# A change to a kernel

A Trainium2 kernel in raw Bass. Each change is traced through the code before it is run; then its result is given, and at the end why.

## The inputs

From the reference program:

~~~python
kernel_name = 'mk_xattn_ffn_d4_seqx_r8_7c3b1a'
~~~

The reference program's inputs, by name, type and shape:

~~~text
x: float32 [64, 64, 128]
ctx_1024: float32 [64, 64, 128]
itok_BxS2_0_2047: int32 [64, 64]
mask_Bx16xSxS2_ff0: float32 [64, 16, 64, 64]
mask_1x1xSxS2_ik1: int32 [1, 1, 64, 64]
L0_xattn_W_q: float32 [128, 256]
L0_xattn_W_k: float32 [128, 256]
L0_xattn_W_v: float32 [128, 128]
L0_xattn_W_o: float32 [128, 128]
L0_xattn_lambda_q1: float32 [16, 8]
L0_xattn_lambda_k1: float32 [16, 8]
L0_xattn_lambda_q2: float32 [16, 8]
L0_xattn_lambda_k2: float32 [16, 8]
L0_xattn_rms_scale: float32 [8]
L0_ffn_ln1_g: float32 [128]
L0_ffn_ln1_b: float32 [128]
L0_ffn_w1: float32 [512, 128]
L0_ffn_b1: float32 [512]
L0_ffn_ln2_g: float32 [512]
L0_ffn_ln2_b: float32 [512]
L0_ffn_w2: float32 [128, 512]
L0_ffn_b2: float32 [128]
L1_xattn_wq: float32 [128, 128]
L1_xattn_bq: float32 [128]
L1_xattn_wk: float32 [128, 128]
L1_xattn_bk: float32 [128]
L1_xattn_wv: float32 [128, 128]
L1_xattn_bv: float32 [128]
L1_xattn_wo: float32 [128, 128]
L1_xattn_bo: float32 [128]
L1_ffn_w_router: float32 [128, 8]
L1_ffn_w_up: float32 [7, 128, 512]
L1_ffn_w_gate: float32 [7, 128, 512]
L1_ffn_w_down: float32 [7, 512, 128]
L1_ffn_ws_up: float32 [128, 512]
L1_ffn_ws_gate: float32 [128, 512]
L1_ffn_ws_down: float32 [512, 128]
L2_xattn_Wq_w: float32 [128, 128]
L2_xattn_Wq_b: float32 [128]
L2_xattn_Wk_w: float32 [128, 128]
L2_xattn_Wk_b: float32 [128]
L2_xattn_Wv_w: float32 [128, 128]
L2_xattn_Wv_b: float32 [128]
L2_xattn_Wo_w: float32 [128, 128]
L2_xattn_Wo_b: float32 [128]
L2_ffn_Wr: float32 [128, 64]
L2_ffn_br: float32 [64]
L2_ffn_Wup: float32 [64, 128, 32]
L2_ffn_bup: float32 [64, 32]
L2_ffn_Wgate: float32 [64, 128, 32]
L2_ffn_bgate: float32 [64, 32]
L2_ffn_Wdown: float32 [64, 32, 128]
L2_ffn_bdown: float32 [64, 128]
L3_xattn_Wq: float32 [128, 128]
L3_xattn_bq: float32 [128]
L3_xattn_Wk: float32 [128, 128]
L3_xattn_bk: float32 [128]
L3_xattn_Wv: float32 [128, 128]
L3_xattn_bv: float32 [128]
L3_xattn_Wo: float32 [128, 128]
L3_xattn_bo: float32 [128]
L3_ffn_gate_w: float32 [64, 128]
L3_ffn_gate_bias: float32 [64]
L3_ffn_w_gate: float32 [64, 128, 64]
L3_ffn_w_up: float32 [64, 128, 64]
L3_ffn_w_down: float32 [64, 64, 128]
~~~

## The kernel

This version passes the check below. Parts that the changes do not touch are left out, as marked.

~~~python
from contextlib import ExitStack
import concourse.bass as bass
from concourse import mybir
ALU = mybir.AluOpType
ACT = mybir.ActivationFunctionType
AX = mybir.AxisListType
F32 = mybir.dt.float32
BF16 = mybir.dt.bfloat16
I32 = mybir.dt.int32
U32 = mybir.dt.uint32
P = 128
BATCH, SEQ, D = 64, 64, 128
TOK = BATCH * SEQ
NT = TOK // P
HEADS, DH = 16, 8
EPS = 1e-5
QK_SCALE = DH ** -0.5
MAGIC = 1.5 * 2.0 ** 23
class Memory:
    def __init__(self, nc, stack):
        self.nc, self.stack, self.part, self.sems = nc, stack, "", []
        sb = self.kept
        self.X = sb("X", [P, NT, D], F32)
        self.ctxT = sb("ctxT", [P, TOK], F32)
# ... lines 25 to 34 left out
    def kept(self, name, shape, dt):
        return self.stack.enter_context(self.nc.sbuf_tensor("kept_" + name, shape, dt))
    def sem(self, name):
        self.sems.append(self.nc.alloc_semaphore(name=f"{self.part}_{name}"))
        return self.sems[-1]
# ... lines 40 to 43 left out
class Chain:
    def __init__(self, eng, sem, base=0):
        self.eng, self.sem, self.base, self.n = eng, sem, base, 0
    def link(self, instruction):
        self.n += 1
        instruction.then_inc(self.sem, 1)
        self.eng.wait_ge(self.sem, self.base + self.n)
def wait_past(eng, sem, value):
    if not isinstance(value, int) or value > 0:
        eng.wait_ge(sem, value)
def in_pairs(eng, first, end, step):
    assert first % 2 == 0 and end % 2 == 0
    with eng.Fori(0, (end - first) // 2) as k:
        for u in range(2):
            step(2 * k + (first + u), u, k + first // 2)
def peeled(eng, end, step):
    step(0, 0, 0)
    step(1, 1, 0)
    in_pairs(eng, 2, end, step)
def pipelined(eng, units, stages, period=2):
    stages = [(lead, stage, *(more or (0,))) for lead, stage, *more in stages]
    leads = [lead for lead, _, _ in stages]
    first = -(-(period - min(leads)) // period) * period
    end = (units - max(leads)) // period * period
    def plain(start, stop):
        for s in range(start, stop):
            for lead, stage, beyond in stages:
                if 0 <= s + lead < units + beyond:
                    stage(s + lead, (s + lead) % period, (s + lead) // period)
    if first >= end:
        plain(-max(leads), units - min(leads))
        return
    plain(-max(leads), first)
    with eng.Fori(0, (end - first) // period) as k:
        for s in range(first, first + period):
            for lead, stage, _ in stages:
                stage(period * k + (s + lead), (s + lead) % period, k + (s + lead) // period)
    plain(end, units - min(leads))
def load_all(nc, m, t):
    m.part = "load"
    loaded, built = m.sem("loaded"), m.sem("built")
    with nc.Block() as block:
        @block.sync
        def _(sp):
            x = t["x"].rearrange("(b e) s d -> (e s) b d", e=P // SEQ)
            sp.dma_start(m.X[:, 0:NT // 2, :], x[:, 0:NT // 2, :]).then_inc(loaded, 16)
            sp.dma_start(m.ctxT[:, :], t["ctxT"]).then_inc(m.ctx_in, 16)
# ... lines 91 to 106 left out
def layer_norm(nc, m, part, to_xT=True, router=None, rows=None, also=None, measured=True):
    m.part = part
    with ExitStack() as own:
# ... lines 110 to 114 left out
        psT = own.enter_context(nc.psum_tensor(part + "psT", [P, 2, 512], F32))
# ... lines 116 to 126 left out
        with nc.Block() as block:
            @block.sync
            def _(sp):
# ... lines 130 to 133 left out
                if rows is not None:
# ... lines 135 to 137 left out
                    peeled(sp, groups, write)
# ... lines 139 to 141 left out
            def _(dve):
# ... lines 143 to 154 left out
                dve.tensor_scalar(var[:, :], var[:, :], 1.0 / D, EPS, ALU.mult, ALU.add)
# ... lines 156 to 161 left out
                def normalise(g, u, n):
# ... lines 163 to 182 left out
            def _(act):
# ... lines 184 to 187 left out
                def take(g, u, n):
                    act.wait_ge(hatT_ready, g + 1)
                    if router:
                        wait_past(act, hatT_copied, 2 * (g - 1))
                        act.activation(hatT[:, u, :], psT[:, u, :], ACT.Copy).then_inc(hatT_taken, 1)
                        return
                    act.activation(m.xT[:, bass.ds(512 * g, 512)], psT[:, u, :], ACT.Copy).then_inc(hatT_taken, 1)
                peeled(act, groups, take)
            @block.tensor
            def _(pe):
                if not to_xT:
                    return
                def turn(g, u, n):
# ... lines 201 to 220 left out
def attention_diff(nc, m, part, norm, wq, wk, wv, add_mask, lams, Oall):
# ... lines 222 to 226 left out
    with ExitStack() as own:
        def sb(name, shape, dt=F32):
            return own.enter_context(nc.sbuf_tensor(f"{part}_{name}", shape, dt))
        def pb(name, shape, dt=F32):
            return own.enter_context(nc.psum_tensor(f"{part}_{name}", shape, dt))
# ... lines 232 to 243 left out
        spare = sb("spare", [P, 1])
        loaded = m.sem("loaded")
# ... lines 246 to 267 left out
        with nc.Block() as block:
# ... lines 269 to 305 left out
            def _(pe):
# ... lines 307 to 334 left out
                def turn(i, s, n):
# ... lines 336 to 380 left out
            def _(dve):
# ... lines 382 to 412 left out
                def weigh_down(i, s, n):
# ... lines 414 to 421 left out
                    mine = Oall[:, bass.ds(tile_of(s, n), 1), 64 * (s % 2):64 * (s % 2) + 64].rearrange("p a (h d) -> p (a h) d", d=DH)
                    dve.tensor_tensor(mine, parts[:, :, 0, :], parts[:, :, 1, :], ALU.add).then_inc(o_ready, 1)
                run(dve, [(0, add_masks), (-2, weigh_down), (0, top)])
def attention_rows(nc, m, part, norm, wq, wo, bq, bv, bo, keys, values, keep_mask=None):
    m.part = part
    PAIRS = HEADS // 2
# ... lines 428 to 430 left out
    with ExitStack() as own:
        def sb(name, shape, dt=F32):
            return own.enter_context(nc.sbuf_tensor(f"{part}_{name}", shape, dt))
        def pb(name, shape, dt=F32):
            return own.enter_context(nc.psum_tensor(f"{part}_{name}", shape, dt))
        Wq, Wo = sb("Wq", [P, D]), sb("Wo", [P, D])
        bqc, bvc = sb("bq", [P, 1]), sb("bv", [P, 1])
        bvm, bias = sb("bvm", [P, P]), sb("bias", [P, D])
# ... lines 439 to 450 left out
        loaded = m.sem("loaded")
# ... lines 452 to 475 left out
        psY = pb("psY", [P, 512])
# ... lines 477 to 479 left out
        biased, km_ready, q_done, q_taken = (m.sem(n) for n in ("biased", "km_ready", "q_done", "q_taken"))
        scored, maxed, shifted, turned, exped = (m.sem(n) for n in ("scored", "maxed", "shifted", "turned", "exped"))
        summed, inverted, normed, o_turned, o_taken = (m.sem(n) for n in ("summed", "inverted", "normed", "o_turned", "o_taken"))
        y_ready, x_added = m.sem("y_ready"), m.sem("x_added")
        LOADS = 16 * (5 + (2 if keep_mask is not None else 0))
        run = lambda eng, stages: pipelined(eng, NT, stages, period=SLOTS)
        with nc.Block() as block:
# ... lines 487 to 497 left out
            def _(pool):
                pool.wait_ge(prepared, 2)
                def add_bias(i, s, n):
                    mine = m.X[:, bass.ds(i, 1), :].rearrange("p a d -> p (a d)")
# ... lines 502 to 509 left out
            def _(pe):
# ... lines 511 to 530 left out
                def turn(a):
# ... lines 532 to 559 left out
            def _(act):
# ... lines 561 to 565 left out
                def exponent(a):
                    def half(i, s, n):
                        act.wait_ge(turned, 2 * i + a + 1)
                        wait_past(act, summed, i)
                        act.activation(ET[:, 4 * a:4 * a + 4, :].rearrange("p r q -> p (r q)"), psT[:, :], ACT.Exp,
                                       scale=QK_SCALE).then_inc(exped, 1)
# ... lines 572 to 578 left out
            def _(dve):
# ... lines 580 to 615 left out
                def weigh_down(i, s, n):
# ... lines 617 to 620 left out
                    dve.tensor_tensor(On[:, :, :], O_[:, :, 0:DH], rs[:, :].unsqueeze(2).broadcast_to([P, HEADS, DH]), ALU.mult).then_inc(normed, 1)
                def residual(i, s, n):
                    dve.wait_ge(y_ready, i + 1)
                    dve.wait_ge(biased, i + 1)
                    mine = m.X[:, bass.ds(i, 1), :].rearrange("p a d -> p (a d)")
                    dve.tensor_tensor(mine, mine, psY[:, Y], ALU.add).then_inc(x_added, 1)
                def measure(i, s, n):
                    dve.wait_ge(x_added, i + 1)
                    dve.bn_stats(m.stats[:, bass.ds(i, 1), :].rearrange("p a w -> p (a w)"), m.X[:, bass.ds(i, 1), :].rearrange("p a d -> p (a d)"))
                run(dve, [(0, top), (0, shift(0)), (0, shift(1)), (-1, weigh_down), (-3, measure), (-2, residual)])
def differential_out(nc, m, part, Oall, wo, rms_scale):
# ... lines 632 to 634 left out
    with ExitStack() as own:
        def sb(name, shape, dt=F32):
            return own.enter_context(nc.sbuf_tensor(f"{part}_{name}", shape, dt))
# ... lines 638 to 641 left out
        psT = own.enter_context(nc.psum_tensor(part + "_psT", [P, 2, 512], F32))
        psY = own.enter_context(nc.psum_tensor(part + "_psY", [P, 2, 512], F32))
        loaded, chained, squared, ms_ready, rms_ready = (m.sem(n) for n in ("loaded", "chained", "squared", "ms_ready", "rms_ready"))
        normed, turned, ot_ready, y_ready, x_added = (m.sem(n) for n in ("normed", "turned", "ot_ready", "y_ready", "x_added"))
# ... lines 646 to 648 left out
        with nc.Block() as block:
# ... lines 650 to 654 left out
            def _(dve):
                chain = Chain(dve, chained)
                def norm(g):
                    wait_past(dve, turned, g - 1)
                    dve.tensor_tensor(On[:, g % 2, :].rearrange("p (a w) -> p a w", w=DH), tiles_of(Oall, g).rearrange("p (a w) -> p a w", w=DH),
                                      inv[:, g, :].unsqueeze(2).broadcast_to([P, W, DH]), ALU.mult).then_inc(normed, 1)
                def residual(g):
                    dve.wait_ge(y_ready, g + 1)
                    dve.tensor_tensor(tiles_of(m.X, g), tiles_of(m.X, g), psY[:, g % 2, :], ALU.add).then_inc(x_added, 1)
                def measure(g):
                    dve.wait_ge(x_added, g + 1)
# ... lines 666 to 669 left out
                for g in range(FOUR):
                    dve.wait_ge(squared, g + 1)
                    last = dve.tensor_reduce(ms[:, g, :], sq[:, g, :].rearrange("p (a w) -> p a w", w=DH), AX.X, ALU.add)
                    if g % (FOUR // 2) == FOUR // 2 - 1:
                        chain.link(last)
                        half = HALVES[g // (FOUR // 2)]
                        dve.tensor_scalar(ms[:, half, :], ms[:, half, :], 1.0 / DH, EPS, ALU.mult, ALU.add).then_inc(ms_ready, 1)
                for k, half in enumerate(HALVES):
                    dve.wait_ge(rms_ready, k + 1)
                    chain.link(dve.reciprocal(inv[:, half, :], rms[:, half, :]))
# ... lines 680 to 682 left out
                for g in range(2, FOUR):
                    residual(g - 2)
                    norm(g)
                    measure(g - 2)
                for g in (FOUR - 2, FOUR - 1):
                    residual(g)
                    measure(g)
            @block.scalar
            def _(act):
# ... lines 692 to 696 left out
                for g in range(FOUR):
                    act.wait_ge(turned, g + 1)
                    wait_past(act, y_ready, g - 1)
                    act.activation(OT[:, g % 2, :], psT[:, g % 2, :], ACT.Copy).then_inc(ot_ready, 1)
            @block.tensor
            def _(pe):
                pe.wait_ge(wo_scaled, 1)
                def turn(g):
# ... lines 705 to 709 left out
                def project(g):
                    pe.wait_ge(ot_ready, g + 1)
                    wait_past(pe, x_added, g - 1)
                    for j in range(4):
                        last = pe.matmul(psY[:, g % 2, P * j:P * j + P], OT[:, g % 2, P * j:P * j + P], Wo[:, :], start=True, stop=True)
                    last.then_inc(y_ready, 1)
                turn(0)
                for g in range(1, FOUR):
                    turn(g)
                    project(g - 1)
                project(FOUR - 1)
def norm_of_stats(dve, chain, stats, width, mean, var_eps, tmp):
# ... lines 722 to 725 left out
    dve.tensor_scalar(var_eps, var_eps, 1.0 / width, EPS, ALU.mult, ALU.add)
# ... lines 727 to 729 left out
def bit_ffn(nc, m, t, wks, wvs, bks, keys, values):
    m.part = "bit"
    C = HID0 // P
    G = NT // 4
    with ExitStack() as own:
        def sb(name, shape, dt=F32):
            return own.enter_context(nc.sbuf_tensor(f"bit_{name}", shape, dt))
        def pb(name, shape, dt=F32):
            return own.enter_context(nc.psum_tensor(f"bit_{name}", shape, dt))
# ... lines 739 to 742 left out
        wsum, wmean, winv = sb("wsum", [P, 2]), sb("wmean", [P, 2]), sb("winv", [P, 2])
        g1, b1n, b2 = sb("g1", [P, D]), sb("b1n", [P, D]), sb("b2", [P, D])
        b1, g2, b2n = sb("b1", [P, HID0]), sb("g2", [P, HID0]), sb("b2n", [P, HID0])
        R, tmp = sb("R", [P, NT]), sb("tmp", [P, NT])
        mean2, rstd2, shift2 = sb("mean2", [P, NT]), sb("rstd2", [P, NT]), sb("shift2", [P, NT])
        stats = sb("stats", [P, NT, 6])
        H = sb("H", [P, NT, HID0])
        xh, xq, xqT = sb("xh", [P, 2, 4, D]), sb("xq", [P, 2, 4 * D], BF16), sb("xqT", [P, 2, 4 * D], BF16)
# ... lines 751 to 762 stand in the diff
            sp.dma_start(w2[:, :], t["L0_ffn_w2"]).then_inc(loaded, 16)
            for dst, name in ((g1, "ln1_g"), (b1n, "ln1_b"), (b2, "b2"), (b1, "b1"), (g2, "ln2_g"), (b2n, "ln2_b")):
                sp.dma_start(dst[:, :], t["L0_ffn_" + name].partition_broadcast(P)).then_inc(loaded, 16)
            for l in range(LAYERS):
                sp.dma_start(kw[:, l, :], wks[l]).then_inc(loaded, 16)
                sp.dma_start(vw[:, l, :], wvs[l]).then_inc(loaded, 16)
                sp.dma_start(kb[:, l:l + 1], bks[l].rearrange("(p a) -> p a", a=1)).then_inc(loaded, 16)
        layer_norm(nc, m, "ln1", to_xT=False, also=loads)
        m.part = "bit"
        psT = pb("psT", [P, 2, 1024], BF16)
        psH = pb("psH", [P, 4, HID0])
        psY = pb("psY", [P, 2, 512])
        chained, wsum_ready, wtot_ready, wq_ready, wT_turned, wT_ready = (m.sem(n) for n in (
            "chained", "wsum_ready", "wtot_ready", "wq_ready", "wT_turned", "wT_ready"))
# ... lines 777 to 782 stand in the diff
        PAIRS = NT // 2
# ... lines 784 to 807 stand in the diff
                dve.wait_ge(loaded, LOADS)
                dve.tensor_reduce(wsum[:, 0:1], w1[:, :, :], AX.XY, ALU.add, apply_absolute_value=True)
                dve.tensor_reduce(wsum[:, 1:2], w2[:, :], AX.X, ALU.add, apply_absolute_value=True).then_inc(wsum_ready, 1)
                dve.wait_ge(r_out, 1)
                chain.link(dve.reciprocal(tmp[:, :], R[:, :]))
                chain.link(dve.tensor_tensor(R[:, :], m.rstd[:, :], tmp[:, :], ALU.mult))
                dve.wait_ge(wtot_ready, 1)
                chain.link(dve.tensor_scalar(wmean[:, :], psY[:, 0, 0:2], 1.0 / (HID0 * D), EPS, ALU.mult, ALU.max))
                chain.link(dve.reciprocal(winv[:, :], wmean[:, :]))
                dve.tensor_scalar(w1[:, :, :], w1[:, :, :], winv[:, 0:1], 1.0, ALU.mult, ALU.min)
                chain.link(dve.tensor_scalar(w2[:, :], w2[:, :], winv[:, 1:2], 1.0, ALU.mult, ALU.min))
                dve.tensor_scalar(w1[:, :, :], w1[:, :, :], -1.0, MAGIC, ALU.max, ALU.add)
                chain.link(dve.tensor_scalar(w2[:, :], w2[:, :], -1.0, MAGIC, ALU.max, ALU.add))
                dve.tensor_scalar(w1q[:, :, :], w1[:, :, :], MAGIC, None, ALU.subtract)
                dve.tensor_scalar(w2q[:, :], w2[:, :], MAGIC, None, ALU.subtract).then_inc(wq_ready, 1)
# ... lines 823 to 834 left out
                def quantise(g, u, n):
# ... lines 836 to 840 left out
                    c.link(dve.tensor_reduce(amax[:, :], x, AX.X, ALU.max, apply_absolute_value=True))
                    c.link(dve.tensor_scalar(amax[:, :], amax[:, :], EPS, 1.0 / 127.0, ALU.max, ALU.mult))
                    dve.tensor_scalar(undo[:, u, :], amax[:, :], wmean[:, 0:1], None, ALU.mult)
                    c.link(dve.reciprocal(scale[:, :], amax[:, :]))
                    for j in range(4):
                        last = dve.tensor_scalar(xh[:, u, j, :], xh[:, u, j, :], scale[:, j:j + 1], 127.0, ALU.mult, ALU.min)
                    c.link(last)
                    c.link(dve.tensor_scalar(x, x, -128.0, MAGIC, ALU.max, ALU.add))
                    assert c.n == A_LINKS
                    dve.tensor_scalar(xq[:, u, :], x.rearrange("p j d -> p (j d)"), MAGIC, None, ALU.subtract).then_inc(xq_ready, 1)
                def bias(g, u, n):
                    for j in range(4):
                        i = 4 * g + j
                        dve.wait_ge(up_ready, i + 1)
                        dve.scalar_tensor_tensor(H[:, bass.ds(i, 1), :].rearrange("p a h -> p (a h)"), psH[:, j, :], undo[:, u, j:j + 1], b1[:, :],
                                                 ALU.mult, ALU.add).then_inc(biased, 1)
                def measure(g, u, n):
                    dve.wait_ge(gelued, 4 * g + 4)
                    for j in range(4):
# ... lines 860 to 899 stand in the diff
                pool.wait_ge(cleared, 1)
                for j in range(2):
                    ones_at = VS[:, :, :, j, :].rearrange("p u i (r w) -> p (u i) r w", w=2 * DH + 2)[:, :, :, j * (DH + 1) + DH:j * (DH + 1) + DH + 1]
                    pool.memset(ones_at, 1.0).then_inc(cleared, 1)
                def affine_x(g, u, n):
                    row = lambda v: v[:, :].unsqueeze(1).broadcast_to([P, 4, D])
                    pool.wait_ge(xn_ready, g + 1)
# ... lines 907 to 912 stand in the diff
                    pool.wait_ge(n_ready, k + 1)
                    pool.tensor_tensor(hn[:, s, :, :], hn[:, s, :, :], row(g2), ALU.mult).then_inc(affined, 1)
                    pool.wait_ge(affined, 2 * k + 1)
                    pool.tensor_tensor(hn[:, s, :, :], hn[:, s, :, :], row(b2n), ALU.add).then_inc(affined, 1)
                pipelined(pool, PAIRS, [(0, affine)], period=4)
            @block.scalar
            def _(act):
                act.wait_ge(r_in, 1)
                act.activation(R[:, :], tmp[:, :], ACT.Sqrt).then_inc(r_out, 1)
                def take(g, u, n):
# ... lines 923 to 935 stand in the diff
                def normalise(k, s, n):
                    wait_past(act, hq_ready, k - 3)
                    for j in range(2):
# ... lines 939 to 966 stand in the diff
                pe.matmul(psY[:, 0, 0:2], ones[:, :], wsum[:, :], start=True, stop=True).then_inc(wtot_ready, 1)
                pe.wait_ge(wq_ready, 1)
                for c in range(C):
                    pe.transpose(psT[:, 0, c * P:c * P + P], w1q[:, c, :], m.identb[:, :])
                for c in range(C):
                    last = pe.transpose(psT[:, 1, c * P:c * P + P], w2q[:, c * P:c * P + P], m.identb[:, :])
                last.then_inc(wT_turned, 1)
                pe.wait_ge(wT_ready, 1)
                def turn(g, u, n):
                    pe.wait_ge(xq_ready, g + 1)
                    wait_past(pe, xqT_ready, g - 1)
                    for j in range(4):
                        last = pe.transpose(psT[:, u, j * D:j * D + D], xq[:, u, j * D:j * D + D], m.identb[:, :])
                    last.then_inc(xq_turned, 1)
                def up(g, u, n):
                    pe.wait_ge(xqT_ready, g + 1)
# ... lines 983 to 989 stand in the diff
                    for c in range(2 * C):
                        last = pe.transpose(psT[:, s % 2, c * P:c * P + P], hq[:, s % 2, c * P:c * P + P], m.identb[:, :])
# ... lines 992 to 1014 stand in the diff
def expert_ffn(nc, m, t):
    C, G = HID1 // P, NT // 4
    EARLY = 5
    xs = nc.dram_tensor("ex_xs", (BLOCKS * P, D), F32, kind="Internal").ap()
    ys = nc.dram_tensor("ex_ys", (BLOCKS * P, D), F32, kind="Internal").ap()
    with ExitStack() as own:
        def sb(name, shape, dt=F32):
            return own.enter_context(nc.sbuf_tensor(f"ex_{name}", shape, dt))
        def pb(name, shape, dt=F32):
            return own.enter_context(nc.psum_tensor(f"ex_{name}", shape, dt))
# ... lines 1025 to 1040 left out
        S = sb("S", [P, NT, D])
        idx = sb("idx", [P, 4], I32)
        row = sb("row", [P, 4, D])
        out = sb("out", [P, 4, D])
        GT, hT = sb("GT", [P, 2, P]), sb("hT", [P, 2, 512])
        zero, spare = sb("zero", [P, D]), sb("spare", [P, 1])
        loaded, w_loaded = m.sem("loaded"), m.sem("w_loaded")
# ... lines 1048 to 1056 left out
        psU, psG, psH = pb("psU", [P, 2, 512]), pb("psG", [P, 2, 512]), pb("psH", [P, 2, 512])
        psX, psY = pb("psX", [P, 512]), pb("psY", [P, 512])
# ... lines 1059 to 1069 left out
        def shared_down(pe, q, c, g, half):
# ... lines 1071 to 1073 left out
            for j in range(4):
                last = pe.matmul(psH[:, half, j * D:j * D + D], h[:, c % 2, j * P:j * P + P], wd[:, EXP1 - 1, c, :],
# ... lines 1076 to 1081 left out
        def shared_take(act, g, half):
            act.wait_ge(down_done, C * g + C)
            act.activation(S[:, bass.ds(4 * g, 4), :].rearrange("p j d -> p (j d)"), psH[:, half, :], ACT.Copy).then_inc(s_written, 1)
        def shared_product(eng, q, u, up=psU):
            eng.wait_ge(gated, q + 1)
            wait_past(eng, down_done, q - 1)
            eng.tensor_tensor(h[:, u, :], up[:, u, :], sg[:, u, :], ALU.mult).then_inc(h_ready, 1)
        ON_POOL = 4
        UNITS = EARLY * C
        with nc.Block() as block:
# ... lines 1092 to 1100 left out
            def _(pool):
# ... lines 1102 to 1106 left out
                def scatter(i, s, n):
                    pool.wait_ge(given, i + 1)
                    wait_past(pool, carried, i)
                    pool.tensor_tensor(spare[:, :], zero[:, 0:1], zero[:, 0:1], ALU.add).then_inc(carried, 1)
                    pool.indirect_dma_start(xs, bass.IndirectOffsetOnAxis(ap=idx[:, s:s + 1], axis=0), row[:, s, :], None).then_inc(scattered[s], 16)
# ... lines 1112 to 1115 left out
            def _(act):
                act.wait_ge(shifted, 1)
                act.activation(prob[:, :, :], prob[:, :, :], ACT.Exp).then_inc(exped, 1)
                def silu(q, s, n):
                    if isinstance(q, int) and q < ON_POOL:
                        act.wait_ge(up_ready, q + 1)
                        wait_past(act, h_ready, q - 1)
                        act.activation(upc[:, s % 2, :], psU[:, s % 2, :], ACT.Copy).then_inc(up_taken, 1)
                    shared_silu(act, q, s % 2)
                def take(q, s, n):
# ... lines 1126 to 1129 left out
            def _(pe):
                def up(q, s, n):
                    shared_up(pe, q, s % C, 2 * n + s // C)
                def down(q, s, n):
                    shared_down(pe, q, s % C, 2 * n + s // C, s // C)
                pe.wait_ge(w_loaded, 48)
                for q in range(UNITS):
# ... lines 1137 to 1139 left out
                    if q == 2:
# ... lines 1141 to 1144 left out
                        pe.matmul(psY[:, 0:EXP1], onesb[:, :], incb[:, :, NT - 1], start=True, stop=True).then_inc(counted, 1)
# ... lines 1146 to 1210 left out
        with nc.Block() as block:
# ... lines 1212 to 1223 left out
            def _(pe):
                def turn(b, s, n):
# ... lines 1226 to 1230 left out
                def up(b, s, n):
# ... lines 1232 to 1236 left out
                def turn_h(b, s, n):
# ... lines 1238 to 1242 left out
                def down(b, s, n):
# ... lines 1244 to 1267 left out
            def _(dve):
# ... lines 1269 to 1272 left out
                def take_h(b, s, n):
# ... lines 1274 to 1278 left out
        asked, gathered, carried, combined, x_added = m.sem("asked"), [m.sem(f"gathered{s}") for s in range(4)], *(
            m.sem(n) for n in ("carried", "combined", "x_added"))
        LATE = range(UNITS, G * C)
        with nc.Block() as block:
# ... lines 1283 to 1306 left out
            def _(dve):
# ... lines 1308 to 1313 left out
                def combine(i, s, n):
                    dve.wait_ge(gathered[s % 4], 16 * (2 * n + s // 4) + 16)
                    dve.wait_ge(s_written, 2 * n + s // 4 + 1)
                    mine = S[:, bass.ds(i, 1), :].rearrange("p a d -> p (a d)")
                    dve.scalar_tensor_tensor(mine, row[:, s % 4, :], weight[:, bass.ds(i, 1)], mine, ALU.mult, ALU.add).then_inc(combined, 1)
                def residual(i, s, n):
                    dve.wait_ge(combined, i + 1)
                    mine = m.X[:, bass.ds(i, 1), :]
# ... lines 1322 to 1351 left out
        last = dve.tensor_tensor(o[:, :, way, :, 1 - way, :], a, b, ALU.min)
    return last
def grouped_ffn(nc, m, t):
    C = EXP2 * HID2 // P
    EC = EXP2 // C
    with ExitStack() as own:
        def sb(name, shape, dt=F32, on=own):
            return on.enter_context(nc.sbuf_tensor(f"gr_{name}", shape, dt))
        def pb(name, shape, dt=F32, on=own):
            return on.enter_context(nc.psum_tensor(f"gr_{name}", shape, dt))
# ... lines 1362 to 1377 left out
        with ExitStack() as routing:
            S = sb("S", [P, NT, EXP2], on=routing)
# ... lines 1380 to 1393 left out
            loaded = m.sem("loaded")
# ... lines 1395 to 1420 left out
            with nc.Block() as block:
# ... lines 1422 to 1438 left out
                def _(act):
# ... lines 1440 to 1445 left out
                    def take_group(turn):
                        for j in range(CHUNKS * TILES):
# ... lines 1448 to 1452 left out
                            bias = bu[:, c:c + 1] if is_up else bg[:, c:c + 1]
# ... lines 1454 to 1585 left out
        with ExitStack() as second:
# ... lines 1587 to 1594 left out
            psY, psN = pb("psY", [P, 4, D], on=second), pb("psN", [P, 4], on=second)
            r, one = sb("r", [P, 4], on=second), sb("one", [EXP2, 1], on=second)
            chained, part_ready, fs_in, parts_in = (m.sem(n) for n in ("chained", "part_ready", "fs_in", "parts_in"))
            staged, up_ready, pooled, gated, h_ready, down_done, x_added = (m.sem(n) for n in (
# ... lines 1599 to 1610 left out
            with nc.Block() as block:
# ... lines 1612 to 1623 left out
                def _(pool):
                    def product(q, s, g):
                        if s % 4 == 3:
                            return
                        first = 2 * (s % 4)
# ... lines 1629 to 1635 left out
                def _(dve):
# ... lines 1637 to 1670 left out
                    def residual(q, s, g):
# ... lines 1672 to 1685 left out
                def _(pe):
                    def up(q, s, g):
# ... lines 1688 to 1696 left out
                    def down(q, s, g):
# ... lines 1698 to 1721 left out
def capacity_ffn(nc, m, t):
# ... lines 1723 to 1726 left out
    with ExitStack() as own:
        def sb(name, shape, dt=F32, on=own):
            return on.enter_context(nc.sbuf_tensor(f"cap_{name}", shape, dt))
        def pb(name, shape, dt=F32, on=own):
            return on.enter_context(nc.psum_tensor(f"cap_{name}", shape, dt))
# ... lines 1732 to 1735 left out
        with ExitStack() as first:
# ... lines 1737 to 1740 left out
            bias = sb("bias", [P, EXP3], on=first)
# ... lines 1742 to 1879 left out
        with ExitStack() as second:
# ... lines 1881 to 1888 left out
            psQ, psT, psU, psY = (pb(n, [P, 2, 512], on=second) for n in ("psQ", "psT", "psU", "psY"))
# ... lines 1890 to 1894 left out
            with nc.Block() as block:
# ... lines 1896 to 1948 left out
                def _(act):
                    def take(e, s, n):
# ... lines 1951 to 1963 left out
                def _(pe):
# ... lines 1965 to 1969 left out
                    def turn(e, s, n):
# ... lines 1971 to 1973 left out
                    def up(e, s, n):
# ... lines 1975 to 1979 left out
                    def down(e, s, n):
# ... lines 1981 to 1985 left out
        with ExitStack() as third:
            PARTS = 4
            S = sb("sums", [P, ACCS, NT, D], on=third)
            in_ = [m.sem(f"in{q}") for q in range(PARTS)]
            x_added, stored = m.sem("x_added"), m.sem("stored")
            tiles = [slice(NT // PARTS * q, NT // PARTS * (q + 1)) for q in range(PARTS)]
            with nc.Block() as block:
# ... lines 1993 to 1999 left out
                def _(dve):
                    for q in range(PARTS):
                        dve.wait_ge(in_[q], 16 * ACCS)
                        for n in range(ACCS):
                            if n:
                                dve.wait_ge(x_added, ACCS * q + n)
                            mine = m.X[:, tiles[q], :]
# ... lines 2007 to 2013 left out
def program(nc, t):
    with ExitStack() as stack:
# ... lines 2016 to 2024 left out
        keys = nc.dram_tensor("kv_keys", (len(wks), P, TOK), F32, kind="Internal").ap()
        values = nc.dram_tensor("kv_values", (NT, len(wvs), P, 2 * HEADS * (DH + 1)), F32, kind="Internal").ap()
# ... lines 2027 to 2081 left out
~~~

## The check

Each version is built for the chip and then run in the instruction-level simulator with its race detector on. The run must end, and the outputs must be finite and agree with the reference within bounds. A version can fail by a data race, a semaphore race, a deadlock, NaN or inf, wrong values, a read of memory that it has not written, or a refusal by the build. The simulator fills memory that was never written with NaN and refuses most reads of bytes that still belong to an earlier tile.

## Change 1, to the kernel above

~~~diff
--- before.py
+++ after.py
@@ -751,12 +751,12 @@
         amax, scale, undo = sb("amax", [P, 4]), sb("scale", [P, 4]), sb("undo", [P, 2, 4])
         hn = sb("hn", [P, 4, 2, HID0])
         hq, hqT = sb("hq", [P, 2, 2 * HID0], BF16), sb("hqT", [P, 2, 2 * HID0], BF16)
-        top2, scale2, undo2, minus = sb("top2", [P, 2]), sb("scale2", [P, 2]), sb("undo2", [P, 4, 2]), sb("minus", [P, 1])
-        y = sb("y", [P, 2, D])
+        scale2, undo2 = sb("scale2", [P, 2, 2]), sb("undo2", [P, 4, 2])
+        plus, minus, spare = sb("plus", [P, 1]), sb("minus", [P, 1]), sb("spare", [P, 1])
         LAYERS, VW = len(wks), 2 * HEADS // 2 * (DH + 1)
         kw, vw, kb = sb("kw", [P, LAYERS, D]), sb("vw", [P, LAYERS, D]), sb("kb", [P, LAYERS])
-        KS = sb("KS", [P, 2, LAYERS, 2 * P])
-        VS = sb("VS", [P, 2, 2 * LAYERS, 2, VW])
+        KS = hn[:, 0:LAYERS, :, :].rearrange("p l u w -> p u l w")
+        VS = sb("VS", [P, 2, 4 * LAYERS, 2, VW])
         loaded = m.sem("loaded")
         def loads(sp):
             sp.dma_start(w1[:, :, :], t["L0_ffn_w1"].rearrange("(c p) d -> p c d", p=P)).then_inc(loaded, 16)
@@ -777,6 +777,9 @@
         r_in, r_out = m.sem("r_in"), m.sem("r_out")
         xq_ready, xq_turned, xqT_ready, up_ready, biased, gelued = (m.sem(n) for n in (
             "xq_ready", "xq_turned", "xqT_ready", "up_ready", "biased", "gelued"))
+        scale2_ready, scaled2, b2_added = m.sem("scale2_ready"), m.sem("scaled2"), m.sem("b2_added")
+        h_int = psH[:, 0:2, :]
+        top2, limit2 = psH[:, 2, 0:2], psH[:, 2, 2:4]
         n_ready, hq_ready, hq_turned, hqT_ready, down_ready, x_added = (m.sem(n) for n in (
             "n_ready", "hq_ready", "hq_turned", "hqT_ready", "down_ready", "x_added"))
         affined, rounded, xn_ready, x_affined = m.sem("affined"), m.sem("rounded"), m.sem("xn_ready"), m.sem("x_affined")
@@ -784,24 +787,24 @@
         LOADS = 16 * (8 + 3 * LAYERS)
         cleared, projected, kv_taken = m.sem("cleared"), m.sem("projected"), m.sem("kv_taken")
         kv_out = [m.sem(f"kv_out{u}") for u in range(2)]
-        keys_at = lambda l: psH[:, l // 2, 2 * P * (l % 2):2 * P * (l % 2) + 2 * P]
+        JOBS = LAYERS + 4
         with nc.Block() as block:
             @block.sync
             def _(sp):
-                def write_kv(k, s, n):
-                    u = s % 2
-                    sp.wait_ge(kv_taken, k + 1)
-                    sp.dma_start(keys[:, :, bass.ds(2 * P * k, 2 * P)].rearrange("l p w -> p l w"), KS[:, u, :, :]).then_inc(kv_out[u], 16)
+                def write_kv(g, u, n):
+                    sp.wait_ge(kv_taken, JOBS * (g + 1))
+                    sp.dma_start(keys[:, :, bass.ds(4 * P * g, 4 * P)].rearrange("l p w -> p l w"), KS[:, u, :, :]).then_inc(kv_out[u], 16)
                     for b in range(2):
-                        dst = values[bass.ds(2 * k, 2), :, :, b * VW:b * VW + VW].rearrange("i l (t k) w -> k (i l) t w", t=2)
+                        dst = values[bass.ds(4 * g, 4), :, :, b * VW:b * VW + VW].rearrange("i l (t k) w -> k (i l) t w", t=2)
                         sp.dma_start(dst, VS[64 * b:64 * b + 64, u, :, :, :]).then_inc(kv_out[u], 16)
-                pipelined(sp, PAIRS, [(0, write_kv)], period=4)
+                peeled(sp, G, write_kv)
                 for u in range(2):
-                    sp.wait_ge(kv_out[u], 48 * PAIRS // 2)
+                    sp.wait_ge(kv_out[u], 48 * G // 2)
             @block.vector
             def _(dve):
                 chain = Chain(dve, chained)
                 dve.memset(ones[:, :], 1.0)
+                dve.memset(plus[:, :], MAGIC)
                 dve.memset(minus[:, :], -MAGIC)
                 chain.link(dve.tensor_tensor(tmp[:, :], m.rstd[:, :], m.rstd[:, :], ALU.mult))
                 dve.tensor_scalar(tmp[:, :], tmp[:, :], -EPS, 1.0 + EPS, ALU.mult, ALU.add).then_inc(r_in, 1)
@@ -860,40 +863,36 @@
                         dve.bn_stats(stats[:, 4 * g + j, :], H[:, 4 * g + j, :])
                 pipelined(dve, G, [(1, quantise), (2, normalise_x), (0, bias), (-1, measure)])
                 c = Chain(dve, chained, before + A_LINKS * G)
-                c.link(dve.memset(y[:, 0, 0:1], 0.0))
+                c.link(dve.memset(spare[:, :], 0.0))
                 norm_of_stats(dve, c, stats, HID0, mean2[:, :], R[:, :], tmp[:, :]).then_inc(r_in, 1)
                 dve.wait_ge(r_out, 2)
                 c.link(dve.reciprocal(rstd2[:, :], tmp[:, :]))
                 c.link(dve.scalar_tensor_tensor(shift2[:, :], mean2[:, :], -1.0, rstd2[:, :], ALU.mult, ALU.mult))
-                dve.memset(y[:, 0, 0:1], 0.0).then_inc(r_in, 1)
+                dve.memset(spare[:, :], 0.0).then_inc(r_in, 1)
                 before_b = c.base + c.n
-                B_LINKS = 5
-                def quantise_h(k, s, n):
+                B_LINKS = 2
+                def find_scale_h(k, s, n):
                     dve.wait_ge(affined, 2 * k + 2)
-                    wait_past(dve, rounded, k)
                     c = Chain(dve, chained, before_b + B_LINKS * k)
-                    h = hn[:, s, :, :]
-                    c.link(dve.tensor_reduce(top2[:, :], h, AX.X, ALU.max, apply_absolute_value=True))
-                    c.link(dve.tensor_scalar(top2[:, :], top2[:, :], EPS, 1.0 / 127.0, ALU.max, ALU.mult))
-                    dve.tensor_scalar(undo2[:, s, :], top2[:, :], wmean[:, 1:2], None, ALU.mult)
-                    c.link(dve.reciprocal(scale2[:, :], top2[:, :]))
-                    c.link(dve.tensor_scalar(hn[:, s, 0, :], hn[:, s, 0, :], scale2[:, 0:1], 127.0, ALU.mult, ALU.min))
-                    c.link(dve.tensor_scalar(hn[:, s, 1, :], hn[:, s, 1, :], scale2[:, 1:2], 127.0, ALU.mult, ALU.min))
-                    dve.tensor_scalar(h, h, -128.0, MAGIC, ALU.max, ALU.add).then_inc(rounded, 1)
+                    c.link(dve.tensor_reduce(top2, hn[:, s, :, :], AX.X, ALU.max, apply_absolute_value=True))
+                    c.link(dve.tensor_scalar(limit2, top2, EPS, 1.0 / 127.0, ALU.max, ALU.mult))
+                    dve.tensor_scalar(undo2[:, s, :], limit2, wmean[:, 1:2], None, ALU.mult)
+                    dve.reciprocal(scale2[:, s % 2, :], limit2).then_inc(scale2_ready, 1)
+                def clip_h(k, s, n):
+                    dve.wait_ge(scaled2, k + 1)
+                    dve.tensor_scalar(h_int, h_int, MAGIC + 127.0, MAGIC - 128.0, ALU.min, ALU.max).then_inc(rounded, 1)
                 def residual(k, s, n):
                     dve.wait_ge(down_ready, k + 1)
-                    wait_past(dve, x_added, 2 * k)
                     for j in range(2):
-                        last = dve.scalar_tensor_tensor(y[:, j, :], psY[:, s % 2, j * D:j * D + D], undo2[:, s, j:j + 1], b2[:, :], ALU.mult, ALU.add)
+                        mine = m.X[:, bass.ds(2 * k + j, 1), :].rearrange("p a d -> p (a d)")
+                        last = dve.scalar_tensor_tensor(mine, psY[:, s % 2, j * D:j * D + D], undo2[:, s, j:j + 1], mine, ALU.mult, ALU.add)
                     last.then_inc(x_added, 1)
-                    dve.wait_ge(x_added, 2 * k + 1)
-                    tiles = m.X[:, bass.ds(2 * k, 2), :]
-                    dve.tensor_tensor(tiles, tiles, y[:, :, :], ALU.add).then_inc(x_added, 1)
                 def measure_x(k, s, n):
-                    dve.wait_ge(x_added, 2 * k + 2)
+                    dve.wait_ge(x_added, k + 1)
                     for j in range(2):
                         dve.bn_stats(m.stats[:, 2 * k + j, :], m.X[:, 2 * k + j, :])
-                pipelined(dve, PAIRS, [(-2, residual), (0, quantise_h), (-3, measure_x)], period=4)
+                dve.wait_ge(b2_added, G)
+                pipelined(dve, PAIRS, [(0, find_scale_h), (-2, residual), (-3, measure_x), (0, clip_h)], period=4)
             @block.gpsimd
             def _(pool):
                 pool.memset(VS[:, :, :, :, :].rearrange("p u i t w -> p (u i t w)"), 0.0).then_inc(cleared, 1)
@@ -907,6 +906,8 @@
                     pool.tensor_tensor(xh[:, u, :, :], xh[:, u, :, :], row(g1), ALU.mult).then_inc(x_affined, 1)
                     pool.wait_ge(x_affined, 2 * g + 1)
                     pool.tensor_tensor(xh[:, u, :, :], xh[:, u, :, :], row(b1n), ALU.add).then_inc(x_affined, 1)
+                    tiles = m.X[:, bass.ds(4 * g, 4), :]
+                    pool.tensor_tensor(tiles, tiles, row(b2), ALU.add).then_inc(b2_added, 1)
                 peeled(pool, G, affine_x)
                 def affine(k, s, n):
                     row = lambda v: v[:, :].unsqueeze(1).broadcast_to([P, 2, HID0])
@@ -923,13 +924,34 @@
                     act.wait_ge(xq_turned, g + 1)
                     wait_past(act, up_ready, 4 * (g - 1))
                     act.activation(xqT[:, u, :], psT[:, u, 0:4 * D], ACT.Copy).then_inc(xqT_ready, 1)
+                def take_kv(g, u, n, q):
+                    act.wait_ge(projected, JOBS * g + q + 1)
+                    if q == 0:
+                        wait_past(act, kv_out[u], 48 * n)
+                    bank = (u + q) % 2
+                    if q < LAYERS:
+                        act.activation(KS[:, u, q, :], psY[:, bank, :], ACT.Identity, bias=kb[:, q:q + 1]).then_inc(kv_taken, 1)
+                        return
+                    i = q - LAYERS
+                    v = psY[:, bank, 0:LAYERS * D].rearrange("p (l r j d) -> p l r j d", l=LAYERS, j=2, d=DH)
+                    for j in range(2):
+                        mine = VS[:, u, LAYERS * i:LAYERS * i + LAYERS, j, :].rearrange("p l (r w) -> p l r w", w=2 * DH + 2)
+                        last = act.activation(mine[:, :, :, j * (DH + 1):j * (DH + 1) + DH], v[:, :, :, j, :], ACT.Copy)
+                    last.then_inc(kv_taken, 1)
+                def take_first(g, u, n):
+                    for q in range(JOBS - 3):
+                        take_kv(g, u, n, q)
                 def gelu(g, u, n):
                     for j in range(4):
                         i = 4 * g + j
                         act.wait_ge(biased, i + 1)
                         act.activation(H[:, i, :], H[:, i, :], ACT.Gelu).then_inc(gelued, 1)
+                        if j < 3:
+                            take_kv(g, u, n, JOBS - 3 + j)
                 act.wait_ge(wT_ready, 1)
-                pipelined(act, G, [(1, take), (0, gelu)])
+                act.wait_ge(cleared, 3)
+                act.wait_ge(loaded, LOADS)
+                pipelined(act, G, [(0, take_first), (1, take), (0, gelu)])
                 act.wait_ge(r_in, 2)
                 act.activation(tmp[:, :], R[:, :], ACT.Sqrt).then_inc(r_out, 1)
                 act.wait_ge(r_in, 3)
@@ -939,28 +961,23 @@
                         last = act.activation(hn[:, s, j, :], H[:, bass.ds(2 * k + j, 1), :].rearrange("p a h -> p (a h)"), ACT.Identity,
                                               bias=shift2[:, bass.ds(2 * k + j, 1)], scale=rstd2[:, bass.ds(2 * k + j, 1)])
                     last.then_inc(n_ready, 1)
+                def to_scale_h(k, s, n):
+                    act.wait_ge(scale2_ready, k + 1)
+                    wait_past(act, hq_ready, k)
+                    for j in range(2):
+                        last = act.activation(psH[:, j, :], hn[:, s, j, :], ACT.Identity, bias=plus[:, 0:1], scale=scale2[:, s % 2, j:j + 1])
+                    last.then_inc(scaled2, 1)
                 def to_integers(k, s, n):
                     act.wait_ge(rounded, k + 1)
                     wait_past(act, hq_turned, k - 1)
-                    act.activation(hq[:, s % 2, :], hn[:, s, :, :].rearrange("p j h -> p (j h)"), ACT.Identity, bias=minus[:, 0:1]).then_inc(hq_ready, 1)
+                    act.activation(hq[:, s % 2, :], h_int.rearrange("p j h -> p (j h)"), ACT.Identity, bias=minus[:, 0:1]).then_inc(hq_ready, 1)
                 def take_h(k, s, n):
                     act.wait_ge(hq_turned, k + 1)
                     wait_past(act, down_ready, k - 1)
                     act.activation(hqT[:, s % 2, :], psT[:, s % 2, :], ACT.Copy).then_inc(hqT_ready, 1)
-                def take_kv(k, s, n):
-                    u = s % 2
-                    act.wait_ge(projected, k + 1)
-                    wait_past(act, kv_out[u], 48 * (2 * n + s // 2))
-                    for l in range(LAYERS):
-                        act.activation(KS[:, u, l, :], keys_at(l), ACT.Identity, bias=kb[:, l:l + 1])
-                    for i in range(2):
-                        v = psH[:, 2 + i, 0:LAYERS * D].rearrange("p (l r j d) -> p l r j d", l=LAYERS, j=2, d=DH)
-                        for j in range(2):
-                            mine = VS[:, u, LAYERS * i:LAYERS * i + LAYERS, j, :].rearrange("p l (r w) -> p l r w", w=2 * DH + 2)
-                            last = act.activation(mine[:, :, :, j * (DH + 1):j * (DH + 1) + DH], v[:, :, :, j, :], ACT.Copy)
-                    last.then_inc(kv_taken, 1)
-                act.wait_ge(cleared, 3)
-                pipelined(act, PAIRS, [(-1, take_h), (2, normalise), (0, to_integers), (0, take_kv)], period=4)
+                for u in range(2):
+                    act.wait_ge(kv_out[u], 48 * G // 2)
+                pipelined(act, PAIRS, [(0, to_scale_h), (-1, take_h), (2, normalise), (0, to_integers)], period=4)
             @block.tensor
             def _(pe):
                 pe.wait_ge(wsum_ready, 1)
@@ -983,7 +1000,19 @@
                     for j in range(4):
                         wait_past(pe, biased, 4 * g + (j - 3))
                         pe.matmul(psH[:, j, :], xqT[:, u, j * D:j * D + D], w1T[:, :], start=True, stop=True).then_inc(up_ready, 1)
-                pipelined(pe, G, [(0, up), (1, turn)])
+                def project_kv(first, end):
+                    def jobs(g, u, n):
+                        for q in range(first, end):
+                            wait_past(pe, kv_taken, JOBS * g + q - 1)
+                            bank = (u + q) % 2
+                            if q < LAYERS:
+                                pe.matmul(psY[:, bank, :], kw[:, q, :], m.ctxT[:, bass.ds(4 * P * g, 4 * P)], start=True, stop=True).then_inc(projected, 1)
+                            else:
+                                pe.matmul(psY[:, bank, 0:LAYERS * D], m.ctxT[:, bass.ds(P * (4 * g + (q - LAYERS)), P)],
+                                          vw[:, :, :].rearrange("p l d -> p (l d)"), start=True, stop=True).then_inc(projected, 1)
+                    return jobs
+                pe.wait_ge(loaded, LOADS)
+                pipelined(pe, G, [(0, up), (0, project_kv(0, JOBS - 3)), (1, turn), (0, project_kv(JOBS - 3, JOBS))])
                 def turn_h(k, s, n):
                     pe.wait_ge(hq_ready, k + 1)
                     wait_past(pe, hqT_ready, k - 1)
@@ -992,23 +1021,14 @@
                     last.then_inc(hq_turned, 1)
                 def down(k, s, n):
                     pe.wait_ge(hqT_ready, k + 1)
-                    wait_past(pe, x_added, 2 * (k - 1))
+                    wait_past(pe, x_added, k - 1)
                     for j in range(2):
                         for c in range(C):
                             last = pe.matmul(psY[:, s % 2, j * D:j * D + D], hqT[:, s % 2, (j * C + c) * P:(j * C + c) * P + P], w2T[:, c, :],
                                              start=(c == 0), stop=(c == C - 1))
                     last.then_inc(down_ready, 1)
-                def project_kv(k, s, n):
-                    wait_past(pe, kv_taken, k)
-                    for l in range(LAYERS):
-                        pe.matmul(keys_at(l), kw[:, l, :], m.ctxT[:, bass.ds(2 * P * k, 2 * P)], start=True, stop=True)
-                    for i in range(2):
-                        last = pe.matmul(psH[:, 2 + i, 0:LAYERS * D], m.ctxT[:, bass.ds(P * (2 * k + i), P)],
-                                         vw[:, :, :].rearrange("p l d -> p (l d)"), start=True, stop=True)
-                    last.then_inc(projected, 1)
-                pe.wait_ge(loaded, LOADS)
-                pe.wait_ge(biased, NT)
-                pipelined(pe, PAIRS, [(-1, down), (0, turn_h), (1, project_kv)], period=4)
+                pe.wait_ge(kv_taken, JOBS * G)
+                pipelined(pe, PAIRS, [(-1, down), (0, turn_h)], period=4)
 HID1, EXP1 = 512, 8
 TOP1_SCALE = 2.0
 BLOCKS = (TOK + EXP1 * (P - 1)) // P
~~~

### Trace

1. The hunks in order.
- Buffers: `top2`, `y` and `KS` leave SBUF. `scale2` becomes [P,2,2], `plus` and `spare` are new, `KS` is a view of `hn`, and `VS` doubles.
- Names: semaphores `scale2_ready`, `scaled2`, `b2_added`; `h_int` = psH banks 0-1; `top2`/`limit2` in psH bank 2.
- SP: `write_kv` per group of four tiles; `JOBS = LAYERS + 4`.
- DVE: `plus` memset; `quantise_h` split into `find_scale_h` and `clip_h`; `residual` works in place on `m.X`; `B_LINKS` 2.
- Pool: adds `b2` to `m.X`.
- ACT: `take_kv` moves to phase one; new `to_scale_h`.
- PE: `project_kv` moves to phase one on psY; `down` waits on `x_added` k-1.

2. Sizes. `psT` has 1024 bf16 per bank and `hqT` takes 2*HID0 of it, so HID0 = 512, C = 4. NT = 32, G = 8, PAIRS = 16. PSUM: psT 2, psH 4, psY 2 = 8 banks, unchanged. `wks` is set in left-out lines. The old `psH[:, 2 + i, 0:LAYERS * D]` bounds LAYERS at 4. Four FFNs are printed, and `attention_diff` takes its own `wk, wv`. It is the kind of attention that can run before this layer-0 FFN produces keys, which leaves three later layers: LAYERS = 3, JOBS = 7 (inferred).

3. Does bank parity hold between groups? Job number J = 7g + q, `bank = (u + q) % 2`, u = g % 2. Since 7 is odd, the bank equals J % 2. PE waits `kv_taken` for J-1, so jobs 0..J-2 are taken, including the previous user of the bank. g=0 q=6: bank 0, waits 5. g=1 q=0: J=7, bank 1, waits 6; job 5 was on bank 1 and is taken. g=7 q=6: J=55, bank 1, waits 54. An even JOBS would put a group's last job and the next q=0 in one bank with one take outstanding; this closes only with an odd JOBS, here 7 from the inferred LAYERS = 3.

4. Is psY free before job 0? Its earlier use is `wsum`'s product, read by the linked `wmean`. DVE raises `wq_ready` later and PE waits on that before the weight transposes. Free.

5. `KS[:, u, q, :]` is `hn[:, q, u, :]`, 512 floats, matching `psY[:, bank, :]`. Who else writes `hn`? Only `normalise` and pool `affine`. ACT waits both `kv_out[u]` for 48*8//2 = 192 before the phase-two pipeline. Each u gets four groups of three DMAs, 4*48 = 192, so every store has finished reading.

6. Reuse in phase one: g=2, u=0, n=1 waits `kv_out[0]` 48; g=6, n=3 waits 144. SP issues group g only after `kv_taken` 7(g+1), which follows ACT's wait on the previous store of that half. No two groups of one semaphore are in flight together, and only multiples of 48 are waited for. `VS` has 4*LAYERS = 12 rows per half, filled by i = 0..3; the store names `values[4g..4g+3]` in the same i, l order. Ones and zeros precede through `cleared` 3.

7. Deadlock in phase one? PE: turn(0); up(0), jobs 0-3, turn(1), jobs 4-6. ACT: take(0); jobs 0-3, take(1), then gelu with jobs 4, 5, 6 after j = 0, 1, 2. Job 3 needs `kv_taken` 2, supplied inside `take_first`. ACT take(1) needs turn(1), which needs DVE quantise(1), placed before bias(0) and free of gelu. Job 6 needs 5 taken: ACT job 4 follows gelu 0, needing `biased` 1, from up(0), already issued. Group 1's job 0 needs 6: job 5 in gelu(0). s=2: take_first(2) needs SP's store of group 0, which needs 7 taken. The last trip has no turn(8) or take(8). It moves.

8. Pool's `b2` add writes X tiles 4g..4g+3 after `xn_ready` g+1. Is X still read? The body of `normalise_x` is left out; its semaphore is the one saying `xh` of that group is finished. `b2` itself was loaded before DVE passed LOADS, ahead of `xn_ready`. DVE waits `b2_added` 8 before any residual. Each add increments by one, so 8 means all.

9. Chain counts: `find_scale_h` links twice, B_LINKS = 2; base for k=15 is before_b + 30. `undo2` is unlinked, but `reciprocal` follows it on the same queue and carries `scale2_ready`. The residual's `down_ready` descends from that through `scaled2`, `rounded`, `hq_ready`, `hq_turned`, `hqT_ready`.

10. Operand legality. The Trainium skill's PSUM page lets ScalarE and VectorE read and write PSUM, with 4-byte writes; all new PSUM outputs are fp32. VectorE takes only one tensor input from PSUM: `clip_h`, `limit2` and `reciprocal` have one, and the residual's second input is SBUF.

11. Do ACT and DVE collide in psH? DVE's small work is bank 2; `h_int` is banks 0-1. to_scale_h(k) waits `hq_ready` k, so to_integers(k-1) has read. clip waits `scaled2` k+1, to_integers waits `rounded` k+1. The three strictly alternate. The last up(7) products were all read by bias(7) on DVE before phase two.

12. `hn` slot reuse: normalise(k) waits `hq_ready` k-3, so to_integers(k-4) and thus to_scale_h(k-4) are complete. `scale2` slot s%2: DVE passed clip(k) with `scaled2` k+1 before find_scale_h(k+2).

13. Phase-two order. s=0: find(0), ACT to_scale(0), DVE clip(0), ACT to_integers(0), PE turn_h(0). s=1: take_h(0) waits 1 turned; PE down(0). s=2: find(2) precedes residual(0), whose `down_ready` 1 comes from PE at s=1. down(k) waits `x_added` k-1, i.e. residual(k-2), issued at DVE s=k. Tail: down(15) waits 14, residual(13). No cycle.

14. Numbers: scale*h + MAGIC rounds to an integer at MAGIC's spacing of 1. The limits MAGIC+127 and MAGIC-128 are exact, and `minus` removes MAGIC. Rounding before clipping gives the same integers as clipping first. Adding `b2` earlier changes only last-bit order. `plus` is set at DVE's start, long before `scale2_ready`.

15. Space: VS +13824, KS -6144, y -1024 bytes, small others: about +6.6 KB. The printed buffers plus three 16 KiB kept tensors come to near 196 KB against 208 KiB. Left-out buffers prevent an exact total.

16. No fault is found in the printed lines. The riskiest new access is `KS` aliasing `hn`, closed by `act.wait_ge(kv_out[u], 48 * G // 2)`. Next is the psY parity, closed by `wait_past(pe, kv_taken, JOBS * g + q - 1)` with odd JOBS. The remaining doubts are LAYERS and the unseen space. The forecast is a pass.

Verdict before the run: it passes the check (chance of passing: 84 in 100).

### Result

The version was refused by the build.

~~~text
AssertionError: a register-held lhsT / LDWEIGHTS address is not supported with float32 operands
  line 981, in bit_ffn: @block.tensor
  line 1015, in _: pipelined(pe, G, [(0, up), (0, project_kv(0, JOBS - 3)), (1, turn), (0, project_kv(JOBS - 3, JOBS))])
  line 80, in pipelined: stage(period * k + (s + lead), (s + lead) % period, k + (s + lead) // period)
  line 1011, in jobs: pe.matmul(psY[:, bank, 0:LAYERS * D], m.ctxT[:, bass.ds(P * (4 * g + (q - LAYERS)), P)],
~~~

## Trying a fix

The message refuses a float32 matmul whose `lhsT` address is held in a register. Line 1011 passes `m.ctxT[:, bass.ds(P * (4 * g + (q - LAYERS)), P)]` as that operand, and line 80 is the stage call inside `eng.Fori`. With G = 8, leads 0 and 1 and period 2, `first` is 2 and `end` is 6, so the loop makes two trips with `g` in a register. The old `project_kv` had leads -1 to 1, period 4 and 16 units: `first` 8, `end` 12, one trip, whose index was likely folded to a number. Moving the stage into phase one set the fault off. The repair must give the V products fixed addresses. Unrolling this PE pipeline alone does so without a staging buffer, copy or semaphore. `kw`, `xqT` and `hqT` already stand at fixed addresses as `lhsT`.

~~~diff
--- before.py
+++ after.py
@@ -1013,5 +1013,9 @@
                     return jobs
                 pe.wait_ge(loaded, LOADS)
-                pipelined(pe, G, [(0, up), (0, project_kv(0, JOBS - 3)), (1, turn), (0, project_kv(JOBS - 3, JOBS))])
+                for step in range(-1, G):
+                    for lead, stage in ((0, up), (0, project_kv(0, JOBS - 3)), (1, turn), (0, project_kv(JOBS - 3, JOBS))):
+                        g = step + lead
+                        if 0 <= g < G:
+                            stage(g, g % 2, g // 2)
                 def turn_h(k, s, n):
                     pe.wait_ge(hq_ready, k + 1)
~~~

Every `g` on PE in phase one is now a Python integer, so line 1011 names a fixed address. The order is the one `pipelined` gives: turn(0) first, no turn(8) last, and the same 56 jobs, waits and increments. No memory is added; PE only carries more instructions. The `@block.tensor` body comes last, so the other engines' bodies were already built. The risk left is a race or a wrong value that the refusal hid, chiefly around `KS` in `hn` and the `psH` reuse. Chance of passing: 85 in 100.

The patched version passed the check.

The run confirms that the PE pipeline with fixed addresses builds and that nothing the refusal hid fails the check; the patched version was not run on a chip. The patch cures the fault for the check, adds no order and keeps every part of the change. It gives up only the PE loop of phase one. The count of 56 jobs rests on the inferred LAYERS = 3. No other printed place in `bit_ffn` needs the same mend.

## Why change 1 failed

The rule comes from the build's message: the address of a float32 lhsT may not be held in a register. It applies to the stationary operand. The keys' matmul takes `m.ctxT` at a register offset as its moving operand, and that was not refused.

Before the change the value products were likely protected by the single trip of their loop; the `Fori` code is not printed, so the folding of its index stays an inference.

On a chip. The build refuses this version, so no program exists and nothing reaches a chip.

The trace in hindsight. Step 10 stopped short: what it says holds, but under "Operand legality" it checked only PSUM outputs and VectorE inputs, and left out the operands of the two moved matmuls. Step 7 walked the PE order by trips without asking which trips are a `Fori` body. Both let a lhsT accepted in the old `project_kv` stand as legal after the move. The printed `pipelined` gives both trip counts, and `ctxT` is declared `F32`; with the builder's rule known, that marks the operand before the run. Step 16 carried the omission on: it found no fault in the printed lines and kept as doubts only `LAYERS` and the unseen space, while the refused operand stands in a printed line.

Step 14 is too strong as well. The old code rounded the product before adding `MAGIC`; ScalarE's scale and bias are one fused multiply-add with a single rounding, as the Trainium skill's page "ScalarE: Activation LUTs" says. A value close to a tie can therefore give another integer. The patched version keeps this arithmetic and stayed within the check's bounds.

To carry over. When a float32 matmul moves into another loop, compute that loop's trip count and check whether its lhsT address now depends on the loop register; the moving operand is a separate question.
